# Single staging buffers for the merged score and value weights in the prologue, and extra TensorE warm-up at the start of the self-attention block

A Trainium2 kernel in raw Bass, reviewed for correctness before it was run.

## The reference

~~~python
import numpy as np
import jax
import jax.numpy as jnp
def _softmax(x, axis=-1):
    return jax.nn.softmax(x, axis=axis)
def _gelu(x):
    return jax.nn.gelu(x, approximate=True)
def _silu(x):
    return jax.nn.silu(x)
def _sigmoid(x):
    return jax.nn.sigmoid(x)
def _layernorm(x, axis=-1, eps=1e-05):
    m = jnp.mean(x, axis=axis, keepdims=True)
    v = jnp.var(x, axis=axis, keepdims=True)
    return (x - m) / jnp.sqrt(v + eps)
def _scatter_add(tgt, idx, src, axis=0):
    return tgt.at[idx].add(src)
def _segment_sum(src, seg, n):
    return jax.ops.segment_sum(src, seg, n)
kernel_name = 'mk_perceiver_d1_seqx_r8_e1b402'
def setup_inputs(seed: int=0):
    np.random.seed(seed)
    _w = jnp.asarray
    def _rec_inputs():
        import jax
        import jax.numpy as jnp
        _rk = jax.random.key(seed)
        x = -0.000929 + 1 * jax.random.normal(jax.random.fold_in(_rk, 1), (4, 128, 128), jnp.float32)
        _lenS = 128 - jax.random.randint(jax.random.fold_in(_rk, 7), (4,), 0, max(1, 128 // 4) + 1, jnp.int32)
        _lenS2 = 2048 - jax.random.randint(jax.random.fold_in(_rk, 8), (4,), 0, max(1, 2048 // 4) + 1, jnp.int32)
        _ctx_1024P = jax.random.normal(jax.random.fold_in(_rk, 11), (4, 16, 128), jnp.float32)
        _ctx_1024c = jax.random.dirichlet(jax.random.fold_in(_rk, 511), 0.3 * jnp.ones((16,), jnp.float32), (4, 2048))
        _ctx_1024t = jnp.einsum('bsk,bkd->bsd', _ctx_1024c, _ctx_1024P)
        _ctx_1024t = _ctx_1024t * jax.lax.rsqrt(jnp.mean(jnp.square(_ctx_1024t)) + 1e-12) * 0.953939
        ctx_1024 = 0.000227908 + 0.99994 * (_ctx_1024t + 0.3 * jax.random.normal(jax.random.fold_in(_rk, 611), (4, 2048, 128), jnp.float32))
        fside_BxSxS2_0 = jax.random.uniform(jax.random.fold_in(_rk, 12), (4, 128, 2048), jnp.float32, 0.0, 0.999998)
        _validS = jnp.arange(128)[None, :] < _lenS[:, None]
        _validS2 = jnp.arange(2048)[None, :] < _lenS2[:, None]
        _causal = jnp.tril(jnp.ones((128, 128), dtype=bool))
        mask_Bx1x1xS2_ff0 = jnp.where(jnp.ones((4, 1, 1, 2048), dtype=bool), 0.0, -1000000000.0).astype(jnp.float32)
        return (x, ctx_1024, fside_BxSxS2_0, mask_Bx1x1xS2_ff0)
    x, ctx_1024, fside_BxSxS2_0, mask_Bx1x1xS2_ff0 = _rec_inputs()
    def _L0_xattn_setup():
        import jax, jax.numpy as jnp
        import numpy as np
        B, F, T = (2, 64, 64)
        D, N, H = (128, 16, 64)
        K = 32
        FILT = 512
        L = 4
        EPS = 1e-06
        def _glorot(key, shape, fan_in, fan_out):
            lim = np.sqrt(6.0 / (fan_in + fan_out)).astype(np.float32)
            return jax.random.uniform(key, shape, jnp.float32, -lim, lim)
        def _norm(x):
            m = jnp.mean(x, axis=-1, keepdims=True)
            s = jnp.sqrt(jnp.mean((x - m) ** 2, axis=-1, keepdims=True))
            return (x - m) / (s + EPS)
        def _attention(x, src, dist, bias, Wq, Wk, Wv, Wo, Wth, bth, Wto, bto):
            q = jnp.einsum('bfd,dnh->bfnh', x, Wq) * H ** (-0.5)
            k = jnp.einsum('btd,dnh->btnh', src, Wk)
            v = jnp.einsum('btd,dnh->btnh', src, Wv)
            hbias = jax.nn.relu(dist[..., None] @ Wth + bth)
            qs_bias = (hbias @ Wto + bto)[..., 0]
            logits = jnp.einsum('btnh,bfnh->bnft', k, q)
            logits = logits + bias + qs_bias[:, None]
            w = jax.nn.softmax(logits, axis=-1)
            out = jnp.einsum('bnft,btnh->bfnh', w, v)
            return jnp.einsum('bfnh,nhd->bfd', out, Wo)
        key = jax.random.key(seed)
        ks = jax.random.split(key, 18)
        inp = {'decoder_inputs': jax.random.normal(ks[0], (B, F, D), jnp.float32), 'encoder_outputs': jax.random.normal(ks[1], (B, T, D), jnp.float32), 'decoder_times_dist': jax.random.uniform(ks[2], (B, F, F), jnp.float32), 'decoder_encoder_times_dist': jax.random.uniform(ks[3], (B, F, T), jnp.float32), 'dec_self_attn_bias': jnp.zeros((B, 1, 1, F), jnp.float32), 'enc_dec_attn_bias': jnp.zeros((B, 1, 1, T), jnp.float32), 'Wq': _glorot(ks[4], (L, D, N, H), D, D), 'Wk': _glorot(ks[5], (L, D, N, H), D, D), 'Wv': _glorot(ks[6], (L, D, N, H), D, D), 'Wo': _glorot(ks[7], (L, N, H, D), D, D), 'Wth': _glorot(ks[8], (L, 1, K), 1, K), 'bth': jnp.zeros((L, K), jnp.float32), 'Wto': _glorot(ks[9], (L, K, 1), K, 1), 'bto': jnp.zeros((L, 1), jnp.float32), 'Wf1': _glorot(ks[10], (L, D, FILT), D, FILT), 'bf1': jnp.zeros((L, FILT), jnp.float32), 'Wf2': _glorot(ks[11], (L, FILT, D), FILT, D), 'bf2': jnp.zeros((L, D), jnp.float32)}
        return inp
    _L0_xattn_all = _L0_xattn_setup()
    _L0_xattn_in = {k: v for k, v in _L0_xattn_all.items() if k in ('Wq', 'Wk', 'Wv', 'Wo', 'Wth', 'bth', 'Wto', 'bto', 'Wf1', 'bf1', 'Wf2', 'bf2')}
    del _L0_xattn_all
    def _L0_attn_setup():
        import jax, jax.numpy as jnp
        import numpy as np
        B, S, D, H = (2, 256, 128, 16)
        DK = D // H
        key = jax.random.key(seed)
        ks = jax.random.split(key, 9)
        s = 0.02
        return {'embeddings': jax.random.normal(ks[0], (B, S, D), jnp.float32), 'Wq': jax.random.normal(ks[1], (H, D, DK), jnp.float32) * s, 'bq': jax.random.normal(ks[2], (H, DK), jnp.float32) * s, 'Wk': jax.random.normal(ks[3], (H, D, DK), jnp.float32) * s, 'bk': jax.random.normal(ks[4], (H, DK), jnp.float32) * s, 'Wv': jax.random.normal(ks[5], (H, D, DK), jnp.float32) * s, 'bv': jax.random.normal(ks[6], (H, DK), jnp.float32) * s, 'Wo': jax.random.normal(ks[7], (D, D), jnp.float32) * s, 'bo': jax.random.normal(ks[8], (D,), jnp.float32) * s}
    _L0_attn_all = _L0_attn_setup()
    _L0_attn_in = {k: v for k, v in _L0_attn_all.items() if k in ('Wq', 'bq', 'Wk', 'bk', 'Wv', 'bv', 'Wo', 'bo')}
    del _L0_attn_all
    def _L0_ffn_setup():
        import jax, jax.numpy as jnp
        import numpy as np
        TOP_K = 2
        key = jax.random.key(seed)
        ks = jax.random.split(key, 6)
        B, S, H, F, E = (4, 256, 128, 512, 8)
        scale = 0.02
        x = jax.random.normal(ks[0], (B, S, H), dtype=jnp.float32)
        gate_w = jax.random.normal(ks[1], (E, H), dtype=jnp.float32) * scale
        w1 = jax.random.normal(ks[2], (E, H, F), dtype=jnp.float32) * scale
        b1 = jnp.zeros((E, F), dtype=jnp.float32)
        w2 = jax.random.normal(ks[3], (E, F, H), dtype=jnp.float32) * scale
        b2 = jnp.zeros((E, H), dtype=jnp.float32)
        return {'x': x, 'gate_w': gate_w, 'w1': w1, 'b1': b1, 'w2': w2, 'b2': b2}
    _L0_ffn_all = _L0_ffn_setup()
    _L0_ffn_in = {k: v for k, v in _L0_ffn_all.items() if k in ('gate_w', 'w1', 'b1', 'w2', 'b2')}
    del _L0_ffn_all
    return {'x': x, 'ctx_1024': ctx_1024, 'fside_BxSxS2_0': fside_BxSxS2_0, 'mask_Bx1x1xS2_ff0': mask_Bx1x1xS2_ff0, 'L0_xattn_Wq': _L0_xattn_in['Wq'], 'L0_xattn_Wk': _L0_xattn_in['Wk'], 'L0_xattn_Wv': _L0_xattn_in['Wv'], 'L0_xattn_Wo': _L0_xattn_in['Wo'], 'L0_xattn_Wth': _L0_xattn_in['Wth'], 'L0_xattn_bth': _L0_xattn_in['bth'], 'L0_xattn_Wto': _L0_xattn_in['Wto'], 'L0_xattn_bto': _L0_xattn_in['bto'], 'L0_xattn_Wf1': _L0_xattn_in['Wf1'], 'L0_xattn_bf1': _L0_xattn_in['bf1'], 'L0_xattn_Wf2': _L0_xattn_in['Wf2'], 'L0_xattn_bf2': _L0_xattn_in['bf2'], 'L0_attn_Wq': _L0_attn_in['Wq'], 'L0_attn_bq': _L0_attn_in['bq'], 'L0_attn_Wk': _L0_attn_in['Wk'], 'L0_attn_bk': _L0_attn_in['bk'], 'L0_attn_Wv': _L0_attn_in['Wv'], 'L0_attn_bv': _L0_attn_in['bv'], 'L0_attn_Wo': _L0_attn_in['Wo'], 'L0_attn_bo': _L0_attn_in['bo'], 'L0_ffn_gate_w': _L0_ffn_in['gate_w'], 'L0_ffn_w1': _L0_ffn_in['w1'], 'L0_ffn_b1': _L0_ffn_in['b1'], 'L0_ffn_w2': _L0_ffn_in['w2'], 'L0_ffn_b2': _L0_ffn_in['b2']}
def reference(x, ctx_1024, fside_BxSxS2_0, mask_Bx1x1xS2_ff0, L0_xattn_Wq, L0_xattn_Wk, L0_xattn_Wv, L0_xattn_Wo, L0_xattn_Wth, L0_xattn_bth, L0_xattn_Wto, L0_xattn_bto, L0_xattn_Wf1, L0_xattn_bf1, L0_xattn_Wf2, L0_xattn_bf2, L0_attn_Wq, L0_attn_bq, L0_attn_Wk, L0_attn_bk, L0_attn_Wv, L0_attn_bv, L0_attn_Wo, L0_attn_bo, L0_ffn_gate_w, L0_ffn_w1, L0_ffn_b1, L0_ffn_w2, L0_ffn_b2):
    import jax
    import jax.numpy as jnp
    def _L0_xattn_ref(decoder_inputs, encoder_outputs, decoder_times_dist, decoder_encoder_times_dist, dec_self_attn_bias, enc_dec_attn_bias, Wq, Wk, Wv, Wo, Wth, bth, Wto, bto, Wf1, bf1, Wf2, bf2):
        import jax, jax.numpy as jnp
        import numpy as np
        B, F, T = (2, 64, 64)
        D, N, H = (128, 16, 64)
        K = 32
        FILT = 512
        L = 4
        EPS = 1e-06
        def _glorot(key, shape, fan_in, fan_out):
            lim = np.sqrt(6.0 / (fan_in + fan_out)).astype(np.float32)
            return jax.random.uniform(key, shape, jnp.float32, -lim, lim)
        def _norm(x):
            m = jnp.mean(x, axis=-1, keepdims=True)
            s = jnp.sqrt(jnp.mean((x - m) ** 2, axis=-1, keepdims=True))
            return (x - m) / (s + EPS)
        def _attention(x, src, dist, bias, Wq, Wk, Wv, Wo, Wth, bth, Wto, bto):
            q = jnp.einsum('bfd,dnh->bfnh', x, Wq) * H ** (-0.5)
            k = jnp.einsum('btd,dnh->btnh', src, Wk)
            v = jnp.einsum('btd,dnh->btnh', src, Wv)
            hbias = jax.nn.relu(dist[..., None] @ Wth + bth)
            qs_bias = (hbias @ Wto + bto)[..., 0]
            logits = jnp.einsum('btnh,bfnh->bnft', k, q)
            logits = logits + bias + qs_bias[:, None]
            w = jax.nn.softmax(logits, axis=-1)
            out = jnp.einsum('bnft,btnh->bfnh', w, v)
            return jnp.einsum('bfnh,nhd->bfd', out, Wo)
        x = decoder_inputs
        for i in range(L):
            y = _attention(_norm(x), encoder_outputs, decoder_encoder_times_dist, enc_dec_attn_bias, Wq[i], Wk[i], Wv[i], Wo[i], Wth[i], bth[i], Wto[i], bto[i])
            x = x + y
            y = jax.nn.relu(_norm(x) @ Wf1[i] + bf1[i]) @ Wf2[i] + bf2[i]
            x = x + y
        return _norm(x)
    def _L0_attn_ref(embeddings, Wq, bq, Wk, bk, Wv, bv, Wo, bo):
        import jax, jax.numpy as jnp
        import numpy as np
        B, S, D, H = (2, 256, 128, 16)
        DK = D // H
        b, s, d = embeddings.shape
        dk = Wq.shape[-1]
        q = jnp.einsum('bsd,hdk->bhsk', embeddings, Wq) + bq[None, :, None, :]
        k = jnp.einsum('bsd,hdk->bhsk', embeddings, Wk) + bk[None, :, None, :]
        v = jnp.einsum('bsd,hdk->bhsk', embeddings, Wv) + bv[None, :, None, :]
        scores = jnp.einsum('bhqk,bhsk->bhqs', q, k) / jnp.sqrt(jnp.float32(dk))
        causal_mask = jnp.triu(jnp.ones((s, s), dtype=bool), k=1)
        scores = jnp.where(causal_mask, jnp.float32(-1000000000.0), scores)
        weights = jax.nn.softmax(scores, axis=-1)
        ctx = jnp.einsum('bhqs,bhsk->bhqk', weights, v)
        concat = ctx.transpose(0, 2, 1, 3).reshape(b, s, d)
        return concat @ Wo + bo
    def _L0_ffn_ref(x, gate_w, w1, b1, w2, b2):
        import jax, jax.numpy as jnp
        import numpy as np
        TOP_K = 2
        E = gate_w.shape[0]
        gate_logits = jnp.einsum('bsh,eh->bse', x, gate_w)
        gate_probs = jax.nn.softmax(gate_logits, axis=-1)
        top_v, top_i = jax.lax.top_k(gate_probs, TOP_K)
        onehot = jax.nn.one_hot(top_i, E, dtype=x.dtype)
        comb_w = jnp.einsum('bsk,bske->bse', top_v, onehot)
        out = jnp.zeros_like(x)
        for e in range(E):
            h = jax.nn.silu(jnp.einsum('bsh,hf->bsf', x, w1[e]) + b1[e])
            y = jnp.einsum('bsf,fh->bsh', h, w2[e]) + b2[e]
            out = out + y * comb_w[..., e:e + 1]
        return out
    x = x + _L0_xattn_ref(_layernorm(x, axis=-1), ctx_1024, fside_BxSxS2_0, fside_BxSxS2_0, mask_Bx1x1xS2_ff0, mask_Bx1x1xS2_ff0, L0_xattn_Wq, L0_xattn_Wk, L0_xattn_Wv, L0_xattn_Wo, L0_xattn_Wth, L0_xattn_bth, L0_xattn_Wto, L0_xattn_bto, L0_xattn_Wf1, L0_xattn_bf1, L0_xattn_Wf2, L0_xattn_bf2)
    x = x + _L0_attn_ref(_layernorm(x, axis=-1), L0_attn_Wq, L0_attn_bq, L0_attn_Wk, L0_attn_bk, L0_attn_Wv, L0_attn_bv, L0_attn_Wo, L0_attn_bo)
    x = x + _L0_ffn_ref(_layernorm(x, axis=-1), L0_ffn_gate_w, L0_ffn_w1, L0_ffn_b1, L0_ffn_w2, L0_ffn_b2)
    return x
_drawn_inputs = setup_inputs
def setup_inputs(seed=0):
    import zlib
    import numpy as np
    out = dict(_drawn_inputs(seed))
    spreads = {'L0_xattn_bth': (0.0, 0.8),
     'L0_xattn_bto': (0.0, 0.8),
     'L0_xattn_bf1': (0.0, 0.1),
     'L0_xattn_bf2': (0.0, 0.1),
     'L0_ffn_b1': (0.0, 0.8),
     'L0_ffn_b2': (0.0, 0.549)}
    factors = {'fside_BxSxS2_0': 8.0,
     'L0_xattn_Wth': 8.0,
     'L0_xattn_Wto': 8.0,
     'L0_attn_Wq': 8.0,
     'L0_attn_bq': 8.0,
     'L0_attn_Wk': 8.0,
     'L0_attn_bk': 8.0,
     'L0_attn_Wv': 3.008,
     'L0_attn_bv': 8.0,
     'L0_attn_Wo': 3.2,
     'L0_attn_bo': 4.338,
     'L0_ffn_gate_w': 4.058,
     'L0_ffn_w1': 7.346,
     'L0_ffn_w2': 6.71}
    for name, (base, spread) in spreads.items():
        noise = np.random.default_rng([zlib.crc32(name.encode()), seed]).standard_normal(out[name].shape)
        drawn = base * np.exp(spread * noise) if base else spread * noise
        out[name] = jnp.asarray(drawn.astype(out[name].dtype))
    for name, factor in factors.items():
        out[name] = (out[name] * factor).astype(out[name].dtype)
    return out
~~~

## The kernel before

This version passed the check below.

Parts that the change does not touch are left out, as marked.

~~~python
from contextlib import ExitStack
import concourse.bass as bass
from concourse import mybir
F32 = mybir.dt.float32
F16 = mybir.dt.float16
ALU = mybir.AluOpType
ACT = mybir.ActivationFunctionType
AX = mybir.AxisListType
B, F, D = 4, 128, 128
T = 2048
L, NH, HD = 4, 16, 64
K = 32
FILT = 512
NB = T // 128
FC = FILT // 128
STEPS = L * B
NORM_EPS = 1e-6
Q_UP = 64.0
LN_EPS = 1e-5
NE = 8
SH, SK = 16, 8
NEG = -1.0e9
LOW = -3.0e38
FIRST, MID, LAST = 0, 1, 2
SMALL = {
# ... lines 26 to 31 left out
QUERY_SLOTS = (4, 8, 12, 0)
LAST_SLOTS = 23
def snap(eng, value):
    return value if isinstance(value, int) else eng.snap(value)
def small_count(kind, s, slot, who="av"):
    def n(k, upto=99):
        return sum(1 for j, w in SMALL[k].items() if w in who and j <= upto)
    if kind == FIRST:
        return n(FIRST, slot)
    if kind == MID:
        return (s - 1) * n(MID) + (n(FIRST) + n(MID, slot))
    return n(FIRST) + (STEPS - 2) * n(MID) + n(LAST, slot)
def by_engine(kind, s, slot):
    own = [j for j in SMALL[kind] if j < slot]
    if own:
        j = max(own)
        return SMALL[kind][j], small_count(kind, s, j, SMALL[kind][j])
    if kind == FIRST:
        return None, 0
    w = SMALL[MID][15]
    return w, small_count(kind, s, -1, w)
CHUNKS_A, CHUNKS_V = 3 * NH + NH // 2, NH // 2
def chunks_a(s, slot, c):
    assert c < 3 or slot % 2 == 1
    return s * CHUNKS_A + (3 * (slot - 1) + slot // 2 + c + 1)
def chunks_v(s, slot):
    assert slot % 2 == 0
    return s * CHUNKS_V + slot // 2
def perceiver(nc, a, out):
    xq, xk, xv, xo = (a["L0_xattn_" + n] for n in ("Wq", "Wk", "Wv", "Wo"))
    score_dram = nc.dram_tensor("score_weights", (L, 128, NH, 128), F32, kind="Internal").ap()
    value_dram = nc.dram_tensor("value_weights", (L, 128, NH, 128), F32, kind="Internal").ap()
# ... lines 64 to 67 left out
    with ExitStack() as top:
        def sem(name):
            return top.enter_context(nc.semaphore(name))
        def sbuf(ctx, name, shape, dtype=F32):
            return ctx.enter_context(nc.sbuf_tensor(name, shape, dtype))
        def psum(ctx, name, shape):
            return ctx.enter_context(nc.psum_tensor(name, shape, F32))
# ... lines 75 to 86 left out
def cross_attention(nc, a, top, mem, sem, sbuf, psum, g_):
# ... lines 88 to 94 left out
    q_t = sbuf(mem, "q_t", [128, 2, NH, 128], F16)
    w_score = sbuf(mem, "w_score", [128, NH, 128])
    w_value = sbuf(mem, "w_value", [128, NH, 128])
    bias = sbuf(mem, "bias", [128, T])
    bias_sum = sbuf(mem, "bias_sum", [128, T])
# ... lines 100 to 160 left out
    def at(s, per, off):
        return s * per + off
    def steps(eng, body):
        body(FIRST, 0)
        with eng.Fori(1, STEPS - 1) as s:
            body(MID, s)
        body(LAST, STEPS - 1)
    def slots(kind):
        return range(LAST_SLOTS if kind == LAST else NH)
    block = mem.enter_context(nc.Block())
    @block.sync
    def _(sp):
        def body(kind, s):
# ... lines 174 to 179 left out
            if kind == MID:
                sp.wait_ge(small, small_count(kind, s, 0))
                lay = snap(sp, (s + 1) // B)
                sp.dma_start(w_score[:, :, :], score_dram[bass.ds(lay, 1)].rearrange("l p n d -> p (l n) d")).then_inc(w_score_in, 16)
            if kind != LAST:
                sp.wait_ge(bias_added, at(s, K, K + 1))
                b2 = snap(sp, (s + 2) % B)
                sp.dma_start(mask[:, :], mask_dram[bass.ds(b2, 1), :].to_broadcast([128, T])).then_inc(mask_loaded, 16)
            if kind != FIRST:
# ... lines 189 to 194 left out
                lay = snap(sp, s // B)
                sp.dma_start(w_value[:, :, :], value_dram[bass.ds(lay, 1)].rearrange("l p n d -> p (l n) d")).then_inc(w_value_in, 16)
        steps(sp, body)
    @block.gpsimd
# ... lines 199 to 222 left out
    def _(pe):
# ... lines 224 to 282 left out
        def project(kind, s, j):
# ... lines 284 to 287 left out
            for i in range(2):
                mm = pe.matmul(ps_m[:, i * 128:(i + 1) * 128], mix_t[:, i * 128:(i + 1) * 128],
                               w_value[:, (head + i) % NH, :], start=True, stop=True)
            mm.then_inc(small, 1)
        def queries(kind, s, j, group):
# ... lines 293 to 296 left out
            for i in range(4):
                mm = pe.matmul(ps_m[:, i * 128:(i + 1) * 128], w_score[:, 4 * group + i, :], x_t[:, :],
                               start=True, stop=True)
            mm.then_inc(small, 1)
        def small_product(kind, s, j):
            if j not in SMALL[kind]:
                return
            take_small(kind, s, j)
            if j % 2 == 1 and j < 20:
# ... lines 306 to 341 left out
    def _(act):
# ... lines 343 to 347 left out
        def chunk_out(kind, s, j, c, extra=()):
            for x_sem, v in extra:
                act.wait_ge(x_sem, v)
            act.wait_ge(turned, at(s, 4 * NH, 4 * (j - 1) + c + 1))
            dst = probs_t[:, ((j + 1) // 2 + 1) % 2, :].rearrange("p (k h f) -> p k h f", k=NB, h=2)
            act.activation(dst[:, 4 * c:4 * c + 4, (j + 1) % 2, :],
                           ps_t[:, c % 2, :].rearrange("p (k f) -> p k f", k=4), ACT.Copy).then_inc(turned_out_a, 1)
        def body(kind, s):
# ... lines 356 to 404 left out
    def _(dve):
        TOTALS = 5 + 2 * 6, 5 + 2 * 8 + 4
        def body(kind, s):
            done = [0]
            total_first, total_mid = TOTALS
            def count():
                if kind == FIRST:
                    return done[0]
                if kind == MID:
                    return (s - 1) * total_mid + (total_first + done[0])
                return total_first + (STEPS - 2) * total_mid + done[0]
            def chain(ins):
                ins.then_inc(dve_step, 1)
                done[0] += 1
                return ins
            def settle():
                dve.wait_ge(dve_step, count())
            def normalise(w, src, dst, ready):
                chain(dve.tensor_scalar(rs[:, w:w + 1], sd[:, w:w + 1], NORM_EPS, None, ALU.add))
                settle()
                chain(dve.reciprocal(rs[:, w:w + 1], rs[:, w:w + 1]))
                settle()
                dve.tensor_scalar(dst[:, :], src[:, :], mom[:, w, 0:1], rs[:, w:w + 1],
                                  ALU.subtract, ALU.mult).then_inc(ready, 1)
            def add_unit(k):
# ... lines 430 to 454 left out
            for j in slots(kind):
# ... lines 456 to 492 left out
                    dve.wait_ge(sd_ready, 1 if kind == FIRST else at(s, 2, 0))
                    normalise(0, x_now, x_n, xn_ready)
                if kind != FIRST and j == 5:
                    dve.wait_ge(sd_ready, at(s, 2, 1) if kind == MID else 2 * s)
                    normalise(1, x_mid, f_n, fn_ready)
                if adds_heads:
                    add_head(j, 0)
                elif with_small and j not in QUERY_SLOTS:
                    dve.wait_ge(small, small_count(kind, s, j))
                    if j in (2, 6, 20):
                        dve.tensor_copy((x_t if j == 2 else f_t)[:, :], ps_m[:, 0:128]).then_inc(small_out_v, 1)
                    else:
                        bp = snap(dve, ((s + (3 if j == 14 else 0)) % B) * D)
                        dve.tensor_tensor(x_all[:, :, :].rearrange("p b d -> p (b d)")[:, bass.ds(bp, D)],
                                          ps_m[:, 0:128], x_mid[:, :], ALU.add).then_inc(small_out_v, 1)
                if kind != LAST:
                    add_unit(2 * j + 1)
                if adds_heads:
                    add_head(j, 1)
                if j in (3, 19) and adds_heads:
                    dve.wait_ge(small_out_v, small_count(kind, s, j, "v"))
                    bp = snap(dve, ((s + (3 if j == 3 else 0)) % B) * D)
                    chain(dve.tensor_tensor(x_mid[:, :], x_all[:, :, :].rearrange("p b d -> p (b d)")[:, bass.ds(bp, D)],
                                            y_sum[:, :], ALU.add))
                    settle()
                    moments_of(1, x_mid, 3)
                    if j == 19:
                        dve.wait_ge(sd_ready, 2 * s + 1)
                        normalise(1, x_mid, f_n, fn_ready)
                if j % 2 == 0 and (kind != FIRST or j >= 1) and j <= NH:
                    dve.wait_ge(turned, at(s, 4 * NH, 4 * j))
                    dst = probs_t[:, ((j + 1) // 2 + 1) % 2, :].rearrange("p (k h f) -> p k h f", k=NB, h=2)
                    dve.tensor_copy(dst[:, 12:16, (j + 1) % 2, :],
                                    ps_t[:, 1, :].rearrange("p (k f) -> p k f", k=4)).then_inc(turned_out_v, 1)
                if with_small and j in QUERY_SLOTS:
                    group = QUERY_SLOTS.index(j)
                    heads = slice(4 * group, 4 * group + 4)
                    dve.wait_ge(upper_ready, at(s, 4, 1 + sorted(QUERY_SLOTS).index(j)))
                    dve.tensor_tensor(q_t[:, 1, heads, :], ps_m[:, :].rearrange("p (n f) -> p n f", n=4),
                                      q_t[:, 0, heads, :], ALU.subtract).then_inc(small_out_v, 1)
            return done[0]
        assert body(FIRST, 0) == TOTALS[0]
        with dve.Fori(1, STEPS - 1) as s:
            assert body(MID, s) == TOTALS[1]
        body(LAST, STEPS - 1)
def prologue(nc, a, mem, sem, sbuf, psum, v):
    x_all, ident, ones, half = v["x_all"], v["ident"], v["ones"], v["half"]
    stats, moments, dev, rdev = v["stats"], v["moments"], v["dev"], v["rdev"]
    ctx_t, side, ctx_n, q_t, w_score, w_value = (v[n] for n in ("ctx_t", "side", "ctx_n", "q_t", "w_score", "w_value"))
    bias, bias_sum, unit, mask, gw_all, gw_act, gw_dve, gw_pool = (
        v[n] for n in ("bias", "bias_sum", "unit", "mask", "gw_all", "gw_act", "gw_dve", "gw_pool"))
    x_t, x_n, x_now, bf1_t = v["x_t"], v["x_n"], v["x_now"], v["bf1_t"]
    unit_ready, bias_added, mask_loaded, mask_ready = (v[n] for n in ("unit_ready", "bias_added", "mask_loaded", "mask_ready"))
    mask_summed = v["mask_summed"]
    score_dram, value_dram = v["score_dram"], v["value_dram"]
    weights = [a["L0_xattn_W" + n].rearrange("l d n h -> l d (n h)") for n in "qkv"]
    wo_dram = a["L0_xattn_Wo"].rearrange("l n h d -> l (n h) d").rearrange("l (c p) d -> l p c d", p=128)
    with ExitStack() as tmp:
        raw = sbuf(tmp, "raw", [128, 2, 4 * NH * HD])
        w_t = sbuf(tmp, "w_t", [128, 3, NH // 2, 128])
        bf1_rows = sbuf(tmp, "bf1_rows", [L * FC, 128])
        w_other = sbuf(tmp, "w_other", [128, 2, NH, 128])
        def merged(i, w):
            return (w_score, w_value)[w][:, :, :] if i % 2 == 1 else w_other[:, w, :, :]
        ps = psum(tmp, "ps_pro", [128, 8, 512])
        filled = sem("filled")
        emptied_a, emptied_v = sem("emptied_a"), sem("emptied_v")
        x_in, gw_in, bf1_in = sem("x_in"), sem("gw_in"), sem("bf1_in")
        side_in = [sem(f"side_in{b}") for b in range(B)]
        raw_in = [sem(f"raw_in{i}") for i in range(2)]
        ctx_in = sem("ctx_in")
        merged_out = sem("score_weights_out"), sem("value_weights_out")
        consts, rows, powed, gw_own = sem("consts"), sem("rows"), sem("powed"), sem("gw_own")
        pro_gw_act = sem("pro_gw_act")
        mask_used = sem("mask_used")
        uppers = sem("uppers")
        fills = []
        for i in range(L):
            fills += [("turn_w", i, w, c) for w in range(3) for c in range(2)]
            fills += [("turn_c", i, 0, c) for c in range(4)]
            fills += [("merge", i, w, c) for w in range(2) for c in range(4)]
        fills += [("turn_b", 0, 0, 0), ("turn_x", 0, 0, 0)] + [("query", 0, 0, c) for c in range(3)]
        where = {f: i for i, f in enumerate(fills)}
        split = [f[0] in ("turn_c", "query") for f in fills]
        by_vector = [split[i] or i % 5 == 1 for i in range(len(fills))]
        def emptied(eng, i):
            eng.wait_ge(emptied_v if by_vector[i] else emptied_a, by_vector[:i + 1].count(by_vector[i]))
        block = tmp.enter_context(nc.Block())
        @block.sync
        def _(sp):
            def store(i):
                for w, dst in enumerate((score_dram, value_dram)):
                    for c in range(4):
                        emptied(sp, where[("merge", i, w, c)])
                    sp.dma_start(dst[L - 1 - i], merged(i, w)).then_inc(merged_out[w], 16)
            gw = gw_all[:, :].rearrange("p (l n) -> p l n", l=L)
            for n, name in enumerate(("Wth", "bth", "Wto")):
                src = a["L0_xattn_" + name]
                if name == "Wth":
                    src = src.rearrange("l i k -> l (i k)")
                elif name == "Wto":
                    src = src.rearrange("l k i -> l (k i)")
                sp.dma_start(gw[:, :, n * K:(n + 1) * K], src.unsqueeze(0).to_broadcast([128, L, K])).then_inc(gw_in, 16)
            for l in range(L):
                sp.dma_start(gw[:, l, 3 * K:3 * K + 1], a["L0_xattn_bto"][l:l + 1, :].to_broadcast([128, 1])).then_inc(gw_in, 16)
            sp.dma_start(side[:, 0:T], v["side_dram"][0]).then_inc(side_in[0], 16)
            sp.dma_start(x_all[:, :, :], v["x_dram"]).then_inc(x_in, 16)
            sp.dma_start(mask[:, :], v["mask_dram"][0:1, :].to_broadcast([128, T])).then_inc(mask_loaded, 16)
            sp.dma_start(bf1_rows[:, :], a["L0_xattn_bf1"].rearrange("l (c p) -> (l c) p", p=128)).then_inc(bf1_in, 16)
            for i in range(L):
                lay = L - 1 - i
                if i >= 2:
                    store(i - 2)
                    sp.wait_ge(filled, where[("merge", i - 2, 1, 3)] + 1)
                for w in range(3):
                    sp.dma_start(raw[:, i % 2, w * 1024:(w + 1) * 1024], weights[w][lay]).then_inc(raw_in[i % 2], 16)
                sp.dma_start(raw[:, i % 2, 3072:4096].rearrange("p (c d) -> p c d", d=128), wo_dram[lay]).then_inc(raw_in[i % 2], 16)
                if i >= 1:
                    sp.wait_ge(filled, where[("turn_c", i - 1, 0, 3)] + 1)
                sp.dma_start(ctx_n[:, :, :], v["ctx_dram"][B - 1 - i]).then_inc(ctx_in, 16)
                if i == 1:
                    sp.wait_ge(mask_used, 1)
                    sp.dma_start(mask[:, :], v["mask_dram"][1:2, :].to_broadcast([128, T])).then_inc(mask_loaded, 16)
                    for b in range(1, B):
                        sp.dma_start(side[:, b * T:(b + 1) * T], v["side_dram"][b]).then_inc(side_in[b], 16)
            for i in (2, 3):
                store(i)
            for w in range(2):
                sp.wait_ge(merged_out[w], 16 * L)
            for b in range(2, B):
                sp.wait_ge(side_in[b], 16)
        @block.gpsimd
        def _(pool):
            pool.memset(ident[:, :], 0.0).then_inc(consts, 1)
            pool.memset(ones[:, :], 1.0).then_inc(consts, 1)
            pool.memset(half[:, 0:1], 0.5).then_inc(consts, 1)
            pool.memset(half[:, 1:2], -0.5).then_inc(consts, 1)
            pool.memset(half[:, 2:3], Q_UP).then_inc(consts, 1)
            pool.wait_ge(consts, 5)
            pool.affine_select(out=ident[:, :], in_=ident[:, :], compare_op=ALU.not_equal, fill=1.0, base=0,
                               pattern=[[-1, 128]], channel_multiplier=1).then_inc(consts, 1)
            pool.wait_ge(gw_in, 16 * (3 + L))
            def add_bto(n):
                pool.wait_ge(mask_loaded, 16 * (n + 1))
                pool.tensor_tensor(mask[:, :], mask[:, :], gw_all[:, 3 * K:3 * K + 1].to_broadcast([128, T]),
                                   ALU.add).then_inc(mask_summed, 1)
                pool.wait_ge(mask_summed, n + 1)
                pool.tensor_tensor(mask[:, :], mask[:, :], half[:, 2:3].to_broadcast([128, T]),
                                   ALU.mult).then_inc(mask_ready, 1)
            pool.wait_ge(rows, 1)
            pool.tensor_tensor(rdev[:, :], dev[:, :], half[:, 1:2].to_broadcast([128, B]), ALU.pow).then_inc(powed, 1)
            add_bto(0)
            pool.wait_ge(rows, 2)
            pool.tensor_tensor(dev[:, 0:1], moments[:, 0, 1:2], half[:, 0:1], ALU.pow).then_inc(powed, 1)
            add_bto(1)
        @block.tensor
        def _(pe):
            pe.wait_ge(consts, 6)
            for n, (what, i, w, c) in enumerate(fills):
                if n >= 8:
                    emptied(pe, n - 8)
                bank = ps[:, n % 8, :]
                if what == "turn_w":
                    if (w, c) == (0, 0):
                        pe.wait_ge(raw_in[i % 2], 64 * (i // 2 + 1))
                    for k in range(4):
                        lo = w * 1024 + (4 * c + k) * 128
                        mm = pe.transpose(bank[:, k * 128:(k + 1) * 128], raw[:, i % 2, lo:lo + 128], ident[:, :])
                elif what == "turn_c":
                    if c == 0:
                        pe.wait_ge(ctx_in, 16 * (i + 1))
                    for k in range(4):
                        mm = pe.transpose(bank[:, k * 128:(k + 1) * 128], ctx_n[:, 4 * c + k, :], ident[:, :])
                elif what == "merge":
                    if (w, c) == (0, 0):
                        for k in range(6):
                            emptied(pe, where[("turn_w", i, k // 2, k % 2)])
                    odd, part = c // 2, c % 2
                    rows_ = slice(64 * odd, 64 * odd + 64)
                    for k in range(4):
                        pair = 4 * part + k
                        if w == 0:
                            lhs, rhs = w_t[rows_, 0, pair, :], w_t[rows_, 1, pair, :]
                        else:
                            lhs = w_t[rows_, 2, pair, :]
                            rhs = raw[rows_, i % 2, 3072 + pair * 128:3072 + (pair + 1) * 128]
                        mm = pe.matmul(bank[:, k * 128:(k + 1) * 128], lhs, rhs, start=True, stop=True)
                elif what == "turn_b":
                    pe.wait_ge(bf1_in, 16)
                    mm = pe.transpose(bank[:, 0:L * FC], bf1_rows[:, :], ident[0:L * FC, 0:L * FC])
                elif what == "turn_x":
                    pe.wait_ge(rows, 3)
                    mm = pe.transpose(bank[:, 0:128], x_n[:, :], ident[:, :])
                else:
                    if c == 0:
                        emptied(pe, where[("turn_x", 0, 0, 0)])
                        for k in range(4):
                            emptied(pe, where[("merge", L - 1, 0, k)])
                    for k in range(4):
                        mm = pe.matmul(bank[:, k * 128:(k + 1) * 128], w_score[:, 4 * c + k, :], x_t[:, :],
                                       start=True, stop=True)
                mm.then_inc(filled, 1)
        def empty(eng, n, vector):
            what, i, w, c = fills[n]
            bank = ps[:, n % 8, :]
            eng.wait_ge(filled, n + 1)
            scale = 1.0
            if what == "turn_w":
                if i >= 1 and (w, c) in ((0, 0), (0, 1)):
                    eng.wait_ge(filled, where[("merge", i - 1, 1, 3)] + 1)
                if w == 0:
                    scale = float(HD) ** -0.5 * Q_UP
                dst, src = w_t[:, w, 4 * c:4 * c + 4, :], bank.rearrange("p (k f) -> p k f", k=4)
            elif what == "turn_c":
                lo = (B - 1 - i) * T + c * 512
                dst, src = ctx_t[:, int(vector), lo:lo + 512], bank
                upper = ctx_t[:, 0, lo:lo + 512]
            elif what == "merge":
                if i >= 2:
                    eng.wait_ge(merged_out[w], 16 * (i - 1))
                odd, part = c // 2, c % 2
                dst = merged(i, w).rearrange("p (m two) d -> p m two d", two=2)[:, 4 * part:4 * part + 4, odd, :]
                src = bank.rearrange("p (k f) -> p k f", k=4)
            elif what == "turn_b":
                dst, src = bf1_t[:, :], bank[:, 0:L * FC]
            elif what == "turn_x":
                dst, src = x_t[:, :], bank[:, 0:128]
            else:
                dst, src = q_t[:, int(vector), 4 * c:4 * c + 4, :], bank.rearrange("p (k f) -> p k f", k=4)
                upper = q_t[:, 0, 4 * c:4 * c + 4, :]
            if split[n] and vector:
                eng.wait_ge(uppers, split[:n + 1].count(True))
                eng.tensor_tensor(dst, src, upper, ALU.subtract).then_inc(emptied_v, 1)
            elif split[n]:
                eng.activation(dst, src, ACT.Copy).then_inc(uppers, 1)
            elif vector:
                eng.tensor_scalar(dst, src, scale, None, ALU.mult).then_inc(emptied_v, 1)
            else:
                eng.activation(dst, src, ACT.Copy, scale=scale).then_inc(emptied_a, 1)
        mine = ([n for n in range(len(fills)) if split[n] or not by_vector[n]],
                [n for n in range(len(fills)) if by_vector[n]])
        def due(n, k):
            return n * (K - 5) < (k - 3) * len(fills)
        @block.scalar
        def _(act):
            act.wait_ge(gw_in, 16 * (3 + L))
            act.activation(gw_act[:, :], gw_all[:, 0:2 * K], ACT.Copy).then_inc(pro_gw_act, 1)
            act.wait_ge(pro_gw_act, 1)
            act.wait_ge(side_in[0], 16)
            nf = 0
            for k in range(K + 1):
                if k >= 2:
                    act.wait_ge(bias_added, k - 1)
                if k == K:
                    act.wait_ge(side_in[1], 16)
                src = side[:, (k // K) * T:(k // K + 1) * T]
                act.activation(unit[:, k % 2, :], src, ACT.Relu, scale=gw_act[:, k % K:k % K + 1],
                               bias=gw_act[:, K + k % K:K + k % K + 1]).then_inc(unit_ready, 1)
                while nf < len(mine[0]) and due(mine[0][nf], k):
                    empty(act, mine[0][nf], False)
                    nf += 1
        @block.vector
        def _(dve):
            n_own = [0]
            def own(ins):
                ins.then_inc(gw_own, 1)
                n_own[0] += 1
                dve.wait_ge(gw_own, n_own[0])
            dve.wait_ge(x_in, 16)
            for b in range(B):
                own(dve.bn_stats(stats[:, b, :], x_all[:, b, :]))
                own(dve.bn_aggr(moments[:, b, :], stats[:, b, :]))
            dve.tensor_scalar(dev[:, :], moments[:, :, 1], LN_EPS, None, ALU.add).then_inc(rows, 1)
            dve.wait_ge(gw_in, 16 * (3 + L))
            wto = gw_all[:, :].rearrange("p (l n) -> p l n", l=L)[:, :, 2 * K:3 * K]
            own(dve.tensor_scalar(wto, wto, Q_UP, None, ALU.mult))
            own(dve.tensor_copy(gw_dve[:, :], gw_all[:, 2 * K:3 * K]))
            nf = 0
            for k in range(K):
                dve.wait_ge(unit_ready, k + 1)
                if k == 0:
                    dve.tensor_scalar(bias_sum[:, :], unit[:, 0, :], gw_dve[:, 0:1], None, ALU.mult).then_inc(bias_added, 1)
                else:
# ... lines 776 to 801 left out
def self_attention_and_experts(nc, a, out, top, mem, sem, sbuf, psum, v):
# ... lines 803 to 835 left out
    rtotal = sbuf(mem, "rtotal", [128, SH])
    mixed_t = sbuf(mem, "mixed_t", [128, 128])
    hid = sbuf(mem, "hid", [128, 2, FC, B * F])
    y = sbuf(mem, "y", [128, B, D])
    g = {n: sbuf(mem, "gate_" + n, [128, B, NE]) for n in ("z", "p", "m", "c", "one", "two", "left", "w")}
    g1 = {n: sbuf(mem, "gcol_" + n, [128, B]) for n in ("top", "sum", "best", "pick", "second", "pick2")}
    ps_a = psum(mem, "ps_a", [128, 4, 512])
    ps_b = psum(mem, "ps_b", [128, 4, 512])
    x_in, att_in, v_in, moe_in = sem("x0_in"), sem("att_in"), sem("v_in"), sem("moe_in")
    zeroed, masked = sem("zeroed"), sem("masked")
    ve_step, dev_in, powed2 = sem("ve_step"), sem("dev_in"), sem("powed2")
    first_norm, rows_n = sem("first_norm"), sem("rows_n")
    pa, pa_out_a, pa_out_v = sem("pa"), sem("pa_out_a"), sem("pa_out_v")
    s_ready, s_shift, s_exp, t_ready, t_out = sem("s_ready"), sem("s_shift"), sem("s_exp"), sem("t_ready"), sem("t_out")
    s_taken = sem("s_taken")
    s_scaled, m_ready, m_out, o_ready, o_out = (sem(n) for n in ("s_scaled", "m_ready", "m_out", "o_ready", "o_out"))
    x_t2, x_t2_out, gl_ready, gl_out, gexp = (sem(n) for n in ("x_t2", "x_t2_out", "gl_ready", "gl_out", "gexp"))
    h_ready, h_out, y_ready, y_out, stored = (sem(n) for n in ("h_ready", "h_out", "y_ready", "y_out", "stored"))
    w_ready, wt_ready, wt_out, bias_ready = (sem(n) for n in ("w_ready", "wt_ready", "wt_out", "bias_ready"))
    gshift, bt_ready, bt_out = sem("gshift"), sem("bt_ready"), sem("bt_out")
    block = mem.enter_context(nc.Block())
    def load_queries_or_keys(eng, w, b, n):
        eng.wait_ge(zeroed, 4)
        for c in range(4):
            eng.dma_start(w[:, c, :, 0:SK], a["L0_attn_W" + n][4 * c:4 * c + 4].rearrange("h d k -> d h k")).then_inc(att_in, 16)
        eng.dma_start(b[:, :, 0:SK], a["L0_attn_b" + n].rearrange("(c j) k -> c j k", j=4)).then_inc(att_in, 16)
    @block.sync
    def _(sp):
        sp.dma_start(x_in0[:, :, :], v["x_dram"]).then_inc(x_in, 16)
        load_queries_or_keys(sp, w_q, b_q_rows, "q")
        for e in range(NE):
            sp.dma_start(w1[:, e, :], a["L0_ffn_w1"][e]).then_inc(moe_in, 16)
            sp.dma_start(w2[:, e * FC:(e + 1) * FC, :], a["L0_ffn_w2"][e].rearrange("(c p) d -> p c d", p=128)).then_inc(moe_in, 16)
        sp.dma_start(b2[:, :], a["L0_ffn_b2"]).then_inc(moe_in, 16)
        sp.wait_ge(y_out, NE)
        sp.dma_start(out.rearrange("b f d -> f b d"), y[:, :, :]).then_inc(stored, 16)
        sp.wait_ge(stored, 16)
    ATT_IN = 16 * (2 + 2 * 5)
    @block.gpsimd
    def _(pool):
        for t in (w_q, w_k):
            pool.memset(t[:, :, :, :], 0.0).then_inc(zeroed, 1)
        for t in (b_q_rows, b_k_rows):
            pool.memset(t[:, :, :], 0.0).then_inc(zeroed, 1)
        pool.memset(causal[:, :], 0.0).then_inc(masked, 1)
        pool.wait_ge(masked, 1)
        pool.affine_select(out=causal[:, :], in_=causal[:, :], compare_op=ALU.is_ge, fill=NEG, base=0,
                           pattern=[[-1, 128]], channel_multiplier=1).then_inc(masked, 1)
        for e in range(NE):
            pool.memset(index[:, :, e], float(e)).then_inc(masked, 1)
        for n in range(3):
            pool.wait_ge(dev_in, n + 1)
            pool.tensor_tensor(rdev[:, :], dev[:, :], half[:, (n > 0):(n > 0) + 1].to_broadcast([128, B]),
                               ALU.pow).then_inc(powed2, 1)
            if n == 1:
                pool.memset(v_wide[:, :], 0.0).then_inc(zeroed, 1)
    @block.tensor
    def _(pe):
        def keep_warm(n, bank):
            for _ in range(n):
                pe.matmul(ps_b[:, bank, 384:512], ident[:, :], ident[:, :], start=True, stop=True)
        pe.wait_ge(att_in, ATT_IN)
        pe.transpose(ps_b[:, 0, 0:NE], gate[:, :], ident[0:NE, 0:NE])
        for i, t in enumerate((b_q_rows, b_k_rows)):
            pe.transpose(ps_b[:, 2, 4 * i:4 * i + 4], t[:, :, :].rearrange("c j k -> c (j k)"), ident[0:4, 0:4])
        pe.transpose(ps_b[:, 1, 0:NE * FC], b1[:, :], ident[0:NE * FC, 0:NE * FC]).then_inc(bt_ready, 1)
        pe.wait_ge(rows_n, B)
        for b in range(B):
            mm = pe.transpose(ps_a[:, 0, b * 128:(b + 1) * 128], xn[:, b, :], ident[:, :])
        mm.then_inc(pa, 1)
        pe.wait_ge(pa_out_v, 1)
        n = 0
        for w in (w_q, w_k):
            for c in range(4):
                bank = 1 + n % 3
                if n >= 3:
                    pe.wait_ge(pa_out_a, n - 2)
                pe.matmul(ps_a[:, bank, :], w[:, c, :, :].rearrange("p j k -> p (j k)"), xn_t[:, :],
                          start=True, stop=True).then_inc(pa, 1)
                n += 1
        pe.wait_ge(bt_out, 4)
        pe.wait_ge(v_in, 16 * 4)
        for b in range(B):
            o = ps_a[:, 0, b * 128:(b + 1) * 128]
            pe.matmul(o, xn_t[:, b * 128:(b + 1) * 128], w_v[:, :, :].rearrange("p h k -> p (h k)"),
                      start=b == 0, stop=False, skip_group_check=True)
            mm = pe.matmul(o, ones[0:1, :], b_v[0:1, :], start=False, stop=True, skip_group_check=True)
        mm.then_inc(pa, 1)
        pe.wait_ge(pa_out_a, 8)
        pe.wait_ge(pa_out_v, 2)
        def logits(b):
            if b >= 1:
                pe.wait_ge(s_taken, b)
            for c in range(4):
                for j in range(4):
                    r = slice(32 * j, 32 * j + 32)
                    mm = pe.matmul(ps_a[:, j, c * 128:(c + 1) * 128], qh[r, c, b * 128:(b + 1) * 128],
                                   kh[r, c, b * 128:(b + 1) * 128], start=True, stop=True)
            mm.then_inc(s_ready, 1)
        def turned(b):
            pe.wait_ge(s_scaled, b + 1)
            for q in range(4):
                n = 4 * b + q
                if n >= 3:
                    pe.wait_ge(t_out, n - 2)
                for c in range(4):
                    mm = pe.transpose(ps_b[:, n % 3, c * 128:(c + 1) * 128], att[:, b % 2, 4 * q + c, :], ident[:, :])
                mm.then_inc(t_ready, 1)
        logits(0)
        keep_warm(10, 0)
        logits(1)
        keep_warm(20, 0)
        turned(0)
        for b in range(B):
            if b + 2 < B:
                logits(b + 2)
            pe.wait_ge(t_out, 4 * b + 4)
            if b >= 1:
                pe.wait_ge(o_out, b)
            for h in range(SH):
                real = 4 * (h % 4) + h // 4
                mm = pe.matmul(ps_b[:, 3, 0:128], v_wide[:, (b * SH + real) * 128:(b * SH + real + 1) * 128],
                               att_t[:, h, :], start=h == 0, stop=h == SH - 1)
            mm.then_inc(m_ready, 1)
            if b + 1 < B:
                turned(b + 1)
            pe.wait_ge(m_out, b + 1)
            pe.matmul(ps_b[:, 3, 128:256], mixed_t[:, :], w_o[:, :], start=True, stop=False)
            pe.matmul(ps_b[:, 3, 128:256], ones[0:1, :], b_o[0:1, :], start=False, stop=True).then_inc(o_ready, 1)
        keep_warm(16, 0)
        pe.wait_ge(rows_n, 2 * B)
        for b in range(B):
# ... lines 968 to 1050 left out
    def _(dve):
# ... lines 1052 to 1133 left out
        def col(n):
            return g1[n][:, :].unsqueeze(2).to_broadcast([128, B, NE])
        dve.wait_ge(gl_ready, 1)
        own(dve.tensor_copy(g["z"][:, :, :], ps_b[:, 3, 0:B * NE].rearrange("p (b e) -> p b e", b=B)))
# ... lines 1138 to 1143 left out
        own(dve.tensor_copy(g["p"][:, :, :], g["left"][:, :, :]))
        for pick in ("one", "two"):
            own(dve.tensor_reduce(g1["best"][:, :], g["left"][:, :, :], AX.X, ALU.max))
            own(dve.tensor_tensor(g["m"][:, :, :], g["left"][:, :, :], col("best"), ALU.is_lt))
# ... lines 1148 to 1151 left out
            if pick == "one":
                own(dve.scalar_tensor_tensor(out=g["left"][:, :, :], in0=g["one"][:, :, :], scalar=-2.0,
                                             in1=g["left"][:, :, :], op0=ALU.mult, op1=ALU.add))
        own(dve.tensor_tensor(g["one"][:, :, :], g["one"][:, :, :], g["two"][:, :, :], ALU.add))
        dve.tensor_tensor(g["w"][:, :, :], g["one"][:, :, :], g["p"][:, :, :], ALU.mult).then_inc(w_ready, 1)
        dve.wait_ge(w_ready, 1)
# ... lines 1158 to 1174 left out
_INS = ["x", "ctx_1024", "fside_BxSxS2_0", "mask_Bx1x1xS2_ff0"] + \
# ... lines 1176 to 1178 left out
def kernel(**inputs):
# ... lines 1180 to 1184 left out
    for name in _INS:
        array = np.ascontiguousarray(inputs[name])
        arrays["in_" + name] = array
        aps[name] = nc.dram_tensor("in_" + name, array.shape, mybir.dt.from_np(array.dtype), kind="ExternalInput").ap()
    out = nc.dram_tensor("out", (B, F, D), F32, kind="ExternalOutput").ap()
    perceiver(nc, aps, out)
    result = run_bass_kernel_spmd(nc, [arrays], core_ids=[0])
    return result.results[0]["out"]
~~~

## The change

The prologue no longer alternates between a scratch tile `w_other` and the resident tiles `w_score`/`w_value` when it builds the merged weights of the four layers. Every layer is merged straight into the resident pair, stored to DRAM, and overwritten once its store has landed, which frees 16 KiB per SBUF partition. Layer 0 is merged last, so it stays in place for the first queries and the first step. The self-attention block also gains two runs of dummy identity matmuls into an idle PSUM bank, to keep the TensorE clock up while loads and the first layernorm finish.

~~~diff
--- before.py
+++ after.py
@@ -550,11 +550,8 @@
     with ExitStack() as tmp:
         raw = sbuf(tmp, "raw", [128, 2, 4 * NH * HD])
         w_t = sbuf(tmp, "w_t", [128, 3, NH // 2, 128])
         bf1_rows = sbuf(tmp, "bf1_rows", [L * FC, 128])
-        w_other = sbuf(tmp, "w_other", [128, 2, NH, 128])
-        def merged(i, w):
-            return (w_score, w_value)[w][:, :, :] if i % 2 == 1 else w_other[:, w, :, :]
         ps = psum(tmp, "ps_pro", [128, 8, 512])
         filled = sem("filled")
         emptied_a, emptied_v = sem("emptied_a"), sem("emptied_v")
         x_in, gw_in, bf1_in = sem("x_in"), sem("gw_in"), sem("bf1_in")
@@ -583,9 +580,9 @@
             def store(i):
                 for w, dst in enumerate((score_dram, value_dram)):
                     for c in range(4):
                         emptied(sp, where[("merge", i, w, c)])
-                    sp.dma_start(dst[L - 1 - i], merged(i, w)).then_inc(merged_out[w], 16)
+                    sp.dma_start(dst[L - 1 - i], (w_score, w_value)[w][:, :, :]).then_inc(merged_out[w], 16)
             gw = gw_all[:, :].rearrange("p (l n) -> p l n", l=L)
             for n, name in enumerate(("Wth", "bth", "Wto")):
                 src = a["L0_xattn_" + name]
                 if name == "Wth":
@@ -707,12 +704,12 @@
                 lo = (B - 1 - i) * T + c * 512
                 dst, src = ctx_t[:, int(vector), lo:lo + 512], bank
                 upper = ctx_t[:, 0, lo:lo + 512]
             elif what == "merge":
-                if i >= 2:
-                    eng.wait_ge(merged_out[w], 16 * (i - 1))
+                if i >= 1:
+                    eng.wait_ge(merged_out[w], 16 * i)
                 odd, part = c // 2, c % 2
-                dst = merged(i, w).rearrange("p (m two) d -> p m two d", two=2)[:, 4 * part:4 * part + 4, odd, :]
+                dst = (w_score, w_value)[w][:, :, :].rearrange("p (m two) d -> p m two d", two=2)[:, 4 * part:4 * part + 4, odd, :]
                 src = bank.rearrange("p (k f) -> p k f", k=4)
             elif what == "turn_b":
                 dst, src = bf1_t[:, :], bank[:, 0:L * FC]
             elif what == "turn_x":
@@ -893,13 +890,15 @@
     def _(pe):
         def keep_warm(n, bank):
             for _ in range(n):
                 pe.matmul(ps_b[:, bank, 384:512], ident[:, :], ident[:, :], start=True, stop=True)
+        keep_warm(26, 3)
         pe.wait_ge(att_in, ATT_IN)
         pe.transpose(ps_b[:, 0, 0:NE], gate[:, :], ident[0:NE, 0:NE])
         for i, t in enumerate((b_q_rows, b_k_rows)):
             pe.transpose(ps_b[:, 2, 4 * i:4 * i + 4], t[:, :, :].rearrange("c j k -> c (j k)"), ident[0:4, 0:4])
         pe.transpose(ps_b[:, 1, 0:NE * FC], b1[:, :], ident[0:NE * FC, 0:NE * FC]).then_inc(bt_ready, 1)
+        keep_warm(6, 3)
         pe.wait_ge(rows_n, B)
         for b in range(B):
             mm = pe.transpose(ps_a[:, 0, b * 128:(b + 1) * 128], xn[:, b, :], ident[:, :])
         mm.then_inc(pa, 1)
~~~

## The check

The check is the build for the chip, then a run in the instruction-level simulator with its race detector on. The run must end, and the outputs must be finite and agree with the reference within bounds. The ways it can end:

A. it passes
B. a data race: two accesses to the same memory (SBUF, PSUM or DRAM) that nothing orders, a PSUM bank conflict among them
C. a semaphore race: a wait that different increments can meet, or an increment or clear that is not ordered with a wait and can change what the wait sees
D. deadlock or hang: instructions wait on each other for ever, whether the build finds the cycle, the simulator stops, or the run times out
E. NaN or inf turns up in an output or on the way
F. wrong values: finite, but they differ from the reference by more than the check allows
G. a read of memory that was never written or still holds another tile's data, or an access out of bounds
H. the build refuses the kernel: no space, an operand or instruction that the hardware rules do not allow, or a check of the builder such as low-precision accumulation
I. the chip stops the program with an error

## The review, before the run

**Reuse of `w_score`/`w_value` (highest risk).**
- ACT and DVE write them in the "merge" fills. The SP stores read them, and PE reads `w_score` in the "query" fills.
- Store of layer i follows all its writers: `emptied(sp, where[("merge", i, w, c)])` runs for all four c before the DMA.
- Writers of layer i ≥ 1 wait for `merged_out[w]` ≥ 16·i, so stores 0..i-1 have landed. The old bound 16·(i-1) would be one short for a single buffer; the new one is right.
- Writes of one region by different engines in successive layers are ordered through the same chain.

**Semaphore ambiguity.** The Trainium skill's DMA page warns that two DMAs in flight on one semaphore can meet a wait early. Here store(i) cannot be issued before merge(i) is emptied, and merge(i) waits for store(i-1). Each `merged_out[w]` therefore has one DMA in flight at a time. Its final value is 64 = 16·L, as waited.

**Final contents.** i = 3 stores `dst[0]`, so layer 0 remains in both tiles, as before. PE waits for the four `("merge", L - 1, 0, k)` fills before the queries. SP waits for both stores before the block ends.

**Deadlock.** Per layer there are 6 + 4 + 8 = 18 fills, and 77 in all. merge(0) is fills 10–17, merge(1) 28–35, merge(2) 46–53, merge(3) 64–71.
- SP issues store(0) only at i = 2, store(1) at i = 3, and stores 2 and 3 after the loop.
- Before store(1), SP waits for fills 17 and 27. Before store(2), it waits for fills 35 and 45. All of these precede the merge that needs the store.
- raw(2) follows store(0), and raw(3) follows store(1). turn_w(3) starts at fill 54, past merge(1), so there is no cycle.
- By `due`, ACT reaches fill 28 at k = 13, DVE fill 31 at k = 14, merge(2) at k = 20 and merge(3) at k = 26. The previous merge has been emptied by k = 9, 16 and 22 respectively.

**Place of least trust.** store(0) lies behind `sp.wait_ge(mask_used, 1)` at i = 1, and the increment of `mask_used` is in lines not shown, probably in DVE's k loop.
- ACT now blocks at k = 13, after issuing unit 13, until store(0) lands. DVE must therefore use the first mask by its trip 13.
- The old version already needed it by trip 16: raw(2) sits behind the same wait, and fills 36 and 37 fall due at k = 16.
- Only a mask add at k = 14, 15 or 16 would have passed before and would hang now. The mask needs one load and two Pool ops, and a late add would have stalled raw(2) in the old kernel, so an earlier trip is much more likely.

**Warm-up matmuls.**
- They write `ps_b[:, 3, 384:512]`; nothing reads the dummy values.
- During the second run ACT or DVE may be reading banks 0–2 after `bt_ready`. The Trainium skill's PSUM page makes collisions a matter of bank and quadrant, and bank 3 is separate.
- Bank 3's first real use is `ps_b[:, 3, 0:128]`, later in PE's own order with its own `start`. No accumulation group is open there earlier.
- `ident` was written in the prologue and is live throughout.
- The first run precedes any semaphore wait in this block, so it relies on the block boundary ordering it after the cross-attention PSUM readers. The unguarded Pool memsets of `w_q` over reused SBUF already rely on that boundary.
- No semaphore count changes.

**Build and numerics.** SBUF use falls. The `rearrange` applies to a [128, 16, 128] view of the same shape as before. Visible code has no remaining use of `merged` or `w_other`. The arithmetic is unchanged.

Chances: A 0.83, B 0.03, C 0.01, D 0.09, E 0.005, F 0.015, G 0.005, H 0.01, I 0.005.

Forecast: A.

## The result

The version passed the check.

## Which parts matter

Each of these was run through the same check:

- the change without its part at lines 554 to 556 (from `w_other = sbuf(tmp, "w_other", [128, 2, NH, 128])`) of the kernel before: passed the check

## Why

**One buffer pair for four layers.** ACT and DVE write `w_score` and `w_value` in the "merge" fills, and the stores issued by SP read them. Two lines close the loop. A store is issued only after `emptied(sp, where[("merge", i, w, c)])` has passed for all four `c`. A writer of layer i ≥ 1 first passes `eng.wait_ge(merged_out[w], 16 * i)`, so the stores of layers 0 to i-1 have landed.

The wait cannot be met early. Store i needs merge i emptied, and merge i needs store i-1 landed, so each `merged_out[w]` has one DMA in flight at a time. The total is 64, which `sp.wait_ge(merged_out[w], 16 * L)` expects.

The likely slip is to drop `w_other` and keep the old `if i >= 2` with `16 * (i - 1)`. Merge 1 would then have no wait, while SP does not reach `store(0)` until its i = 2 trip. ACT could overwrite layer 0 of the fill order before it is saved, giving a race or wrong weights in `dst[3]`. This was not run.

**No cycle.** Each layer has 18 fills. Merges 0 to 3 are fills 10–17, 28–35, 46–53 and 64–71. In SP's code order, `store(0)` opens trip 2, `store(1)` opens trip 3, and stores 2 and 3 follow the loop.
- Before `store(1)`, SP waits for fills 17 and 27, both ahead of merge 1's first fill, 28. It then waits for merge 1 to be emptied, which needs no store later than store 0, already issued.
- Before `store(2)`, it waits for fills 35 and 45, both ahead of 46. Merge 2 needs no store later than store 1, issued earlier.
- Merge 3 needs store 2, which needs merge 2 emptied and nothing later.

**The tightest point.** `sp.wait_ge(mask_used, 1)` in trip 1 precedes `store(0)`. ACT meets fill 28 at k = 13, because 28·27 = 756 is below 10·77 = 770. It has already issued unit 13 by then. The new wait therefore requires `mask_used` to rise without any unit past 13. Before the change, the raw load for i = 2 sat behind the same wait, and ACT needed it for fill 37 at k = 16. The increment is in lines not printed. The pass shows that it comes early enough, though not in which trip.

**Layer 0 at the end.** i = 3 merges `lay` 0, so the resident pair holds the layer that the first queries use. PE waits for the four `("merge", L - 1, 0, k)` fills before reading `w_score`.

**Warm-up.** Both calls write `ps_b[:, 3, 384:512]`. The transposes between them use banks 0, 2 and 1, whose readers may be active after `bt_ready`. Putting the second call on one of those banks could have collided with those readers, since the PSUM page of the Trainium skill counts collisions by bank and quadrant. This was not run. In the printed lines, bank 3's next use comes later in PE's own order and opens with `start=h == 0`. The first call waits on nothing and relies on the block boundary behind the cross-attention block.

**What the part run tells.** With the `w_other` allocation and `merged` left in place, the kernel still passed. The allocation is 2·16·128·4 = 16 KiB per partition, so the freed space is not what lets this version build. That run leaves the new wait in force, so it does not test it. No run isolates the wait or the warm-up, and no timing is shown.

## On a chip

No run on a chip is shown. The pass does not show whether the dummy matmuls raise the TensorE clock: the Trainium skill's page on TensorE ties that to a free-running window of about 3.4 µs, so the gain may vary from run to run. It also gives no measure of what waiting for each store before the next merge costs in time.

## The review in hindsight

The forecast of a pass was right. The step that decided it was pairing "Writers of layer i ≥ 1 wait for `merged_out[w]` ≥ 16·i" with the fill numbers. The first settles the overwrite. The second shows that no fill SP waits for before a store needs that store.

The review also found a place where the change tightens an older dependency: `store(0)` behind `mask_used`, now needed by trip 13 where trip 16 had sufficed. It put most of its remaining doubt there, under D. Arguing from the old kernel's own need for the same signal was sound, and the pass agrees with it.

One statement is wider than the printed text. The trip numbers given for DVE, such as fill 31 at k = 14, suppose that its loop uses `due` as ACT's does, and that part of the loop is not printed. The conclusion does not hang on it, because ACT's fill 28 comes first.

## What to carry to other kernels

When two alternating buffers become one, the writer's wait must cover one more completed transfer: here `16 * (i - 1)` became `16 * i`, from i = 1 on. Then follow that wait upstream and list everything the issuing engine waits for before it starts the transfer, to see that none of it needs the blocked writer. For dummy matmuls, check that no other engine is using their PSUM bank at that time, since collisions count by bank and quadrant and not by address. Check also that no accumulation group is open in that bank, since a matmul that starts a group clears the written bits of the whole bank in the quadrants it writes.
